# A change to a kernel

A Trainium2 kernel in raw Bass. Each change is traced through the code before it is run; then its result is given, and at the end why.

## The inputs

From the reference program:

~~~python
kernel_name = 'mk_gps_d1_gnn_r8_e12f5e'
~~~

The reference program's inputs, by name, type and shape:

~~~text
x: float32 [1250, 512]
src: int32 [41250]
dst: int32 [41250]
L0_gnn_W_self: float32 [512, 512]
L0_gnn_W_neigh: float32 [512, 512]
L0_gnn_b: float32 [512]
L0_mix_W_qkv: float32 [1536, 512]
L0_mix_b_qkv: float32 [1536]
L0_mix_W_out: float32 [512, 512]
L0_mix_b_out: float32 [512]
L0_ffn_router_w1: float32 [128, 512]
L0_ffn_router_b1: float32 [128]
L0_ffn_router_w2: float32 [8, 128]
L0_ffn_router_b2: float32 [8]
L0_ffn_norm_s_w: float32 [512]
L0_ffn_norm_s_b: float32 [512]
L0_ffn_norm_t_w: float32 [512]
L0_ffn_norm_t_b: float32 [512]
L0_ffn_sp_in_w: float32 [4, 1536, 512]
L0_ffn_sp_in_b: float32 [4, 1536]
L0_ffn_sp_out_w: float32 [4, 512, 512]
L0_ffn_sp_out_b: float32 [4, 512]
L0_ffn_tq_w: float32 [4, 512, 512]
L0_ffn_tq_b: float32 [4, 512]
L0_ffn_tk_w: float32 [4, 512, 512]
L0_ffn_tk_b: float32 [4, 512]
L0_ffn_tv_w: float32 [4, 512, 512]
L0_ffn_tv_b: float32 [4, 512]
L0_ffn_tp_w: float32 [4, 512, 512]
L0_ffn_tp_b: float32 [4, 512]
L0_ffn_cross_in_w: float32 [1536, 512]
L0_ffn_cross_in_b: float32 [1536]
L0_ffn_cross_out_w: float32 [512, 512]
L0_ffn_cross_out_b: float32 [512]
L0_ffn_norm_mlp_w: float32 [512]
L0_ffn_norm_mlp_b: float32 [512]
L0_ffn_mlp_w1: float32 [2048, 512]
L0_ffn_mlp_b1: float32 [2048]
L0_ffn_mlp_w2: float32 [512, 2048]
L0_ffn_mlp_b2: float32 [512]
~~~

## The kernel

This version passes the check below. Parts that the changes do not touch are left out, as marked.

~~~python
import numpy as np
from contextlib import ExitStack
import concourse.bass as bass
from concourse import mybir
F32 = mybir.dt.float32
F32R = mybir.dt.float32r
F16 = mybir.dt.float16
BF16 = mybir.dt.bfloat16
I32 = mybir.dt.int32
ACT = mybir.ActivationFunctionType
ALU = mybir.AluOpType
AX = mybir.AxisListType
NODES, D, HEADS, EXPERTS = 1250, 512, 8, 4
HD = D // HEADS
SCALE = HD ** -0.5
TOK = 125
NT = NODES // TOK
FB = D // 128
NP = 418
TP = 3 * NP
EDGES = 2 * 20000 + NODES
ET = 125
CH = 3
NCH = EDGES // (ET * CH)
EPC = ET * CH
WIN = 32
NW = 40
DH = NT * WIN
WSHIFT = 512
MAGIC = 12582912.0
NEG = -3.0e38
EPS = 1e-5
MLPQ = 4
BLK = FB * 128
V_GNN, V_MIX, V_MIXO = 0, 4, 16
V_SW, V_SB, V_TW, V_TB = 20, 24, 28, 32
V_CIN, V_COUT, V_MW, V_MB, V_M1, V_M2, V_R1 = 36, 48, 52, 56, 60, 76, 80
NVEC = 81
def slots_of(lengths):
    out = []
    for n in lengths:
        out += [r % 3 for r in range(n)]
    return out
STRETCH = [8] + [3] * 4 + [4] + ([3] * 4 + [4]) * 3 + [8] * 4
SLOTS = slots_of(STRETCH)
def since(k):
    for d in range(1, k + 1):
        if SLOTS[k - d] == SLOTS[k]:
            return d
    return None
def since_in_loop(base, length, passes, r):
    return min(since(base + length * i + r) for i in range(passes))
W_GNN, W_MIX, W_MIXO = 0, 8, 20
W_SP, W_TP, W_CR, W_MLP = 24, 40, 56, 72
assert len(SLOTS) == W_MLP + 32
PROBS, PT = 5, 4
ROUTE_STEPS = 10
EDGE_KEYS, EDGE_INSIDE, EDGE_BOUNDS, EDGE_DONE = 9, 21, 25, 28
AGG_OF, AGG_BANK = [0, 2, 3, 4], [0, 0, 3, 0]
RING = 4
OUT_BANK = 4
T_BANK, T_BANKS = 5, 3
AHEAD = 3
def score_plan(causal):
    plan, at = [], 0
    for n in range(2 * NT):
        g = (n % NT) // 2
        width = 2 * TOK * (g + 1) if causal else NODES
        count = -(-width // 512)
        banks = [(at + j) % RING for j in range(count)]
        if count == 3:
            odd = 2 if banks[2] == 0 else 0
            sizes = [418 if j == odd else 416 for j in range(3)]
        elif count == 2:
            sizes = [width // 2 // 2 * 2, width - width // 2 // 2 * 2]
        else:
            sizes = [width]
        first = [sum(sizes[:j]) for j in range(count)]
        pieces = list(zip(banks, first, sizes))
        plan.append((width, pieces))
        at = (at + count) % RING
    return plan
def runs_of(pieces):
    runs = []
    for bank, first, n in pieces:
        if runs and runs[-1][0] + runs[-1][1] == bank and runs[-1][3] == n:
            runs[-1][1] += 1
        else:
            runs.append([bank, 1, first, n])
    return runs
def build(nc, A, out):
    ctx = ExitStack()
    with ctx:
        def sem(name):
            return ctx.enter_context(nc.semaphore(name))
        place = {"end": -(-nc.sbuf_base // 64) * 64}
        def sb(name, shape, dt, pos=None):
            pos = place["end"] if pos is None else pos
            size = 2 if dt in (F16, BF16) else 4
            for s in shape[1:]:
                size *= s
            place["end"] = pos + -(-size // 64) * 64
            assert place["end"] <= nc.sbuf_usable_end, name
            return nc.alloc_sbuf_tensor_at(name, shape, dt, offset=pos)
# ... lines 105 to 111 left out
        pool_tick = sb("pool_tick", [128, 24], F32)
# ... lines 113 to 116 left out
        xa_hi = sb("xa_hi", [128, FB, TP], F32R)
        xa_lo = sb("xa_lo", [128, FB, TP], F32R)
# ... lines 119 to 181 left out
        q_stack = sb("q_stack", [128, 2, TP], F32R, work_at)
        k_hi = sb("k_hi", [128, 2, TP], F32R)
        k_lo = sb("k_lo", [128, 2, TP], F32R)
        v_feat = sb("v_feat", [128, TP], F32)
# ... lines 186 to 191 left out
        ps = ctx.enter_context(nc.psum_tensor("ps", [128, 8, 512], F32))
        d_x1 = nc.dram_tensor("d_x1", [TOK, NT, D], F32, kind="Internal").ap()
        d_xn = nc.dram_tensor("d_xn", [TOK, NT, D], F32, kind="Internal").ap()
        d_xt = nc.dram_tensor("d_xt", [2, 128, FB, TP], F32, kind="Internal").ap()
# ... lines 196 to 204 left out
        s_w_used = sem("s_w_used")
# ... lines 206 to 239 left out
        s_st_xn = sem("s_st_xn")
        s_x_again = sem("s_x_again")
        s_xn_back = sem("s_xn_back")
        s_x1_back = sem("s_x1_back")
        s_xt_st = sem("s_xt_st")
        s_xt_ld = sem("s_xt_ld")
        s_pool_mm = sem("s_pool_mm")
        s_route = sem("s_route")
        s_route_act = sem("s_route_act")
        s_ld_ev = sem("s_ld_ev")
        s_k_hi = sem("s_k_hi")
        s_k_lo = sem("s_k_lo")
        s_k_half = sem("s_k_half")
        s_q_hi = sem("s_q_hi")
        s_q_lo = sem("s_q_lo")
        s_v = sem("s_v")
        s_vtr = sem("s_vtr")
        s_v_hi = sem("s_v_hi")
        s_v_lo = sem("s_v_lo")
        s_score = sem("s_score")
        s_taken = sem("s_taken")
        s_rowmax = sem("s_rowmax")
        s_exp = sem("s_exp")
        s_recip = sem("s_recip")
        s_prob = sem("s_prob")
# ... lines 265 to 290 left out
        GAP = {0: 0, TR2: NT, TR4: 2 * NT}
        TRD = {0: 0, TR2: 12, TR4: 24}
        TB = [(0, 4), (4, 4), (8, 2)]
        ATT = [
            ("sp", W_SP, False), ("tp", W_TP, True), ("cr", W_CR, False)]
        NBATCH = [2 * sum(g + 1 if c else 5 for g in range(5)) for _, _, c in ATT]
        DELAY = [1, 0, 1]
        DELAY_DVE = [0, 0, 0]
        RECIP_AFTER = 1
        PLAN = [score_plan(c) for _, _, c in ATT]
        def before(a, n, of):
            return sum(of(PLAN[a][x][1]) for x in range(n))
        def so_far(a, i, n, of):
            return 4 * sum(before(x, 2 * NT, of) for x in range(a)) + before(a, 2 * NT, of) * i + before(a, n, of)
        runs_in = lambda pieces: len(runs_of(pieces))
        shifts_in = lambda pieces: int(len(runs_of(pieces)) > 1)
        BASE_B = [sum(4 * n for n in NBATCH[:a]) for a in range(3)]
        def batches(a):
            return [(g, b) for g in range(NT) for b in range(g % 5 + 1 if ATT[a][2] else 5)]
# ... lines 310 to 313 left out
            def scored_to(n):
                while scored[0] < min(n, 2 * NT):
                    steps.append(("s", scored[0], None, None))
                    scored[0] += 1
            def transposed(m):
                if m < len(seq):
                    scored_to(2 * seq[m][0] + 2)
                    steps.append(("t", m, *seq[m]))
# ... lines 322 to 351 left out
        def _(sp):
            sp.dma_start(src_i[:, :], A["src"].rearrange("(p e) -> p e", p=NCH)).then_inc(s_ld_edge, 16)
            sp.dma_start(dst_i[:, :], A["dst"].rearrange("(p e) -> p e", p=NCH)).then_inc(s_ld_edge, 16)
            x_dram = A["x"].rearrange("(t p) d -> p t d", p=TOK)
            sp.dma_start(tok_a[:, :, :], x_dram).then_inc(s_ld_x, 16)
            sp.dma_start(vecs[:, :], A["vecs"]).then_inc(s_ld_vec, 16)
            def weights(k, slot, ago, source):
                if ago is not None:
                    sp.wait_ge(s_w_split, k - ago + 1)
                sp.dma_start(w_raw[:, slot, :], source).then_inc(s_w_raw[slot], 16)
            def block_of(name, index):
                return A[name][bass.ds(index, 1), :, :].rearrange("o p n -> (o p) n")
# ... lines 364 to 368 left out
            for j in range(4):
                k = W_MIXO + j
                weights(k, SLOTS[k], since(k), block_of("w_mix", 12 + j))
            sp.wait_ge(s_w_used, W_MIXO)
            sp.dma_start(x_again[:, :, :], x_dram).then_inc(s_x_again, 16)
            sp.wait_ge(s_x1, NT)
            sp.dma_start(router_w1[:, :, :], A["router_w1"]).then_inc(s_ld_router, 16)
            sp.dma_start(router_w2[:, :], A["router_w2"]).then_inc(s_ld_router, 16)
            sp.dma_start(router_b2[:, :], A["router_b2"]).then_inc(s_ld_router, 16)
            sp.dma_start(d_x1, tok_a[:, :, :]).then_inc(s_st, 16)
            sp.wait_ge(s_ln_done, 2 * NT)
            sp.dma_start(d_xn, tok_b[:, :, :]).then_inc(s_st_xn, 16)
            sp.wait_ge(s_route, ROUTE_STEPS)
            e_sp = sp.value_load(route_i[0:1, 0:1], min_val=0, max_val=EXPERTS - 1)
            e_tp = sp.value_load(route_i[0:1, 1:2], min_val=0, max_val=EXPERTS - 1)
            expert_vec = lambda name, e: A[name][bass.ds(e, 1), :, :].rearrange("o p n -> (o p) n")
            sp.dma_start(sp_vecs[:, :], expert_vec("v_sp", e_sp)).then_inc(s_ld_ev, 16)
            sp.dma_start(tp_vecs[:, :], expert_vec("v_tp", e_tp)).then_inc(s_ld_ev, 16)
            for a, (name, base, _) in enumerate(ATT):
                first = {"sp": e_sp * 16, "tp": e_tp * 16, "cr": 0}[name]
                with sp.Fori(0, 4) as i:
                    for r in range(3):
                        weights(base + 3 * i + r, r, since_in_loop(base, 3, 4, r),
                                block_of("w_" + name, first + 4 * r + i))
                if a == 0:
                    sp.wait_ge(s_tr_act, 24)
                    sp.wait_ge(s_tmp, 24)
                    sp.dma_start(d_xt[0], f32(xb_hi[:, :, :])).then_inc(s_xt_st, 16)
                    sp.dma_start(d_xt[1], f32(xb_lo[:, :, :])).then_inc(s_xt_st, 16)
                for j in range(4):
                    k = base + 12 + j
                    weights(k, SLOTS[k], since(k), block_of("w_" + name, first + 12 + j))
                if a == 0:
                    sp.wait_ge(s_w_used, base + 12)
                    sp.wait_ge(s_xt_st, 32)
                    sp.dma_start(f32(xa_hi[:, :, :]), d_xt[0]).then_inc(s_xt_ld, 16)
                    sp.dma_start(f32(xa_lo[:, :, :]), d_xt[1]).then_inc(s_xt_ld, 16)
            sp.wait_ge(s_w_used, W_MLP)
            sp.wait_ge(s_st_xn, 16)
            sp.dma_start(tok_b[:, :, :], d_xn).then_inc(s_xn_back, 16)
            with sp.Fori(0, MLPQ) as i:
                for r in range(8):
                    weights(W_MLP + 8 * i + r, r % 3, since_in_loop(W_MLP, 8, 4, r), block_of("w_mlp", 8 * i + r))
# ... lines 412 to 420 left out
        def _(pool):
            pool.memset(ident[:, :], 0.0).then_inc(s_const, 1)
            pool.wait_ge(s_const, 1)
            pool.affine_select(out=ident[:, :], in_=ident[:, :], compare_op=ALU.not_equal, fill=1.0, base=0,
                               pattern=[[-1, 128]], channel_multiplier=1).then_inc(s_const, 1)
            pool.memset(causal_mask[:, :], 0.0).then_inc(s_const, 1)
            pool.wait_ge(s_const, 3)
            pool.affine_select(out=causal_mask[:, :], in_=causal_mask[:, :], compare_op=ALU.is_ge, fill=NEG, base=TOK,
                               pattern=[[-1, 3 * TOK]], channel_multiplier=1).then_inc(s_const, 1)
            pool.iota(iota_i[:, :], [[1, DH]], base=0, channel_multiplier=0).then_inc(s_const, 1)
            pool.iota(win_i[:, :], [[1, NW]], base=0, channel_multiplier=0).then_inc(s_const, 1)
            pool.iota(chunk_i[:, :], [[0, 1]], base=1, channel_multiplier=1).then_inc(s_const, 1)
            pool.memset(ones[:, :], 1.0).then_inc(s_const, 1)
            def carry_wait(column=20):
                pool.tensor_tensor(pool_tick[:, column:column + 1], pool_tick[:, 21:22], pool_tick[:, 22:23], ALU.add)
            pool.memset(pool_tick[:, :], 0.0).then_inc(s_const, 1)
            pool.wait_ge(s_const, 9)
            def split(k, slot, ago, count):
                pool.wait_ge(s_w_raw[slot], 16 * count)
                if ago is not None:
                    pool.wait_ge(s_w_used, k - ago + 1)
                carry_wait()
                pool.tensor_copy(w_hi[:, slot, :], w_raw[:, slot, :]).then_inc(s_w_hi, 1)
                pool.wait_ge(s_w_hi, k + 1)
                pool.tensor_tensor(w_lo[:, slot, :], w_raw[:, slot, :], f32(w_hi[:, slot, :]), ALU.subtract)\
                    .then_inc(s_w_split, 1)
            def nth(k):
                return SLOTS[:k + 1].count(SLOTS[k])
            def split_at(k):
                split(k, SLOTS[k], since(k), nth(k))
            def split_loop(base, length, i, r):
                per_pass = sum(x % 3 == r % 3 for x in range(length))
                split(base + length * i + r, r % 3, since_in_loop(base, length, 4, r), nth(base + r) + per_pass * i)
# ... lines 454 to 458 left out
            for j in range(4):
                split_at(W_MIXO + j)
            pool.wait_ge(s_x1, NT)
            pool.memset(mean_col[:, :], 1.0 / NODES).then_inc(s_const, 1)
            pool.iota(expert_no_i[:, :], [[0, 2], [1, EXPERTS]], base=-100, channel_multiplier=0).then_inc(s_const, 1)
            for a, (_, base, causal) in enumerate(ATT):
                plan = score_plan(causal)
                for r in range(3):
                    split_at(base + r)
                def prob(n, i):
                    pool.wait_ge(s_recip, 20 * (4 * a + i) + n + 1)
                    carry_wait(n)
                    p = probs[:, n % PROBS, 0:plan[n][0]]
                    pool.tensor_scalar(p, p, stats[:, n % PROBS, 7:8], 1.0, ALU.mult, ALU.mult).then_inc(s_prob, 1)
                with pool.Fori(0, 3) as i:
                    for n in range(10):
                        prob(n, i)
                    for r in range(3):
                        split_loop(base, 3, i + 1, r)
                    for n in range(10, 20):
                        prob(n, i)
                for n in range(10):
                    prob(n, 3)
                for j in range(3):
                    split_at(base + 12 + j)
                for n in range(10, 20):
                    prob(n, 3)
                split_at(base + 15)
            with pool.Fori(0, MLPQ) as i:
                for r in range(8):
                    split_loop(W_MLP, 8, i, r)
        @block.scalar
        def _(act):
            wide = lambda b: ps[:, b:b + 3, 0:NP]
            flat = lambda ap: ap.rearrange("p (a n) -> p a n", a=3)
            act.wait_ge(s_constv, 2)
            def ln_root(n):
                act.wait_ge(s_ln, 8 * n + 3)
                act.activation(ln_r[:, 1, :], ln_r[:, 0, :], ACT.Sqrt).then_inc(s_ln_sqrt, 1)
# ... lines 498 to 525 left out
            for j in range(FB):
                act.wait_ge(s_w_used, W_GNN + 2 * j + 2)
                if j == 0:
                    act.wait_ge(s_agg_dve, 11)
                act.activation(flat(feat[:, j, :]), wide(3 * (j % 2)), ACT.Relu, bias=vecs[:, V_GNN + j:V_GNN + j + 1])\
                    .then_inc(s_gnn, 1)
            with act.Fori(0, 4) as i:
                def mix_in(dst, bank, r, s):
                    act.wait_ge(s_w_used, W_MIX + 3 * i + (r + 1))
                    act.activation(flat(dst[:, :]), wide(bank), ACT.Identity,
                                   bias=vecs[:, bass.ds(V_MIX + 4 * r + i, 1)]).then_inc(s, 1)
                mix_in(mix_k, 0, 0, s_mk)
                mix_in(mix_q, 3, 1, s_mq)
# ... lines 539 to 551 left out
            act.wait_ge(s_pool_mm, 2)
            act.activation(small[:, 4:5], ps[:, 5, 8:9], ACT.Gelu, bias=vecs[:, V_R1:V_R1 + 1]).then_inc(s_route_act, 1)
            act.wait_ge(s_route, 3)
            act.activation(route[:, 16:24], route[:, 0:8], ACT.Exp, bias=route[:, 8:9], accum_out=route[:, 9:10])\
                .then_inc(s_route_act, 1)
            banks_to_feature(TR2, [(xa_hi, V_SW, V_SB), (xb_hi, V_TW, V_TB)])
            for a, (name, base, causal) in enumerate(ATT):
                plan = score_plan(causal)
                bias, b0 = {"sp": (sp_vecs, 0), "tp": (tp_vecs, 0), "cr": (vecs, V_CIN)}[name]
                if a == 0:
                    act.wait_ge(s_ld_ev, 32)
                nb, seq = NBATCH[a], batches(a)
                with act.Fori(0, 4) as i:
                    P = 4 * a + i
                    act.wait_ge(s_w_used, base + 3 * i + 1)
                    for h in range(2):
                        lo, src = 64 * h, 0
                        col = bias[lo:lo + 64, bass.ds(b0 + i, 1)]
                        for half in (h, 1 - h):
                            ins = act.activation(flat(k_hi[64 * half:64 * half + 64, h, :]),
                                                 ps[lo:lo + 64, 0:3, 0:NP], ACT.Identity, bias=col)
                    ins.then_inc(s_k_hi, 1)
                    act.wait_ge(s_w_used, base + 3 * i + 2)
                    for h in range(2):
                        lo = 64 * h
                        ins = act.activation(flat(q_stack[lo:lo + 64, h, :]), ps[lo:lo + 64, 3:6, 0:NP], ACT.Identity,
                                             bias=bias[lo:lo + 64, bass.ds(b0 + 4 + i, 1)])
                    ins.then_inc(s_q_hi, 1)
                    def exps(n):
                        if shifts_in(plan[n][1]):
                            act.wait_ge(s_rowmax, so_far(a, i, n + 1, shifts_in))
                        act.wait_ge(s_taken, so_far(a, i, n + 1, runs_in))
                        p, st = probs[:, n % PROBS, 0:plan[n][0]], stats[:, n % PROBS, :]
                        least = 2 if shifts_in(plan[n][1]) else 0
                        act.activation(p, p, ACT.Exp, scale=-1.0, bias=st[:, least:least + 1],
                                       accum_out=st[:, 4:5]).then_inc(s_exp, 1)
                    def half_out(g):
                        h = g // 5
                        last = max(m for m, (gg, b) in enumerate(seq) if gg == g)
                        act.wait_ge(s_pv, BASE_B[a] + nb * i + (last + 1))
                        if g >= 1:
                            act.wait_ge(s_o, 10 * P + g)
                        act.activation(o_half[64 * h:64 * h + 64, :], ps[64 * (1 - h):64 * (1 - h) + 64, OUT_BANK, 0:2 * TOK],
                                       ACT.Copy).then_inc(s_o_half, 1)
                    exps(0)
                    act.wait_ge(s_w_used, base + 3 * i + 3)
                    act.activation(flat(v_feat[:, :]), wide(5), ACT.Identity,
                                   bias=bias[:, bass.ds(b0 + 8 + i, 1)]).then_inc(s_v, 1)
                    exps(1)
                    for b, (t0, nt) in enumerate(TB):
                        act.wait_ge(s_vtr, 3 * P + (b + 1))
                        src = ps[0:TOK, 6 + b % 2, 0:nt * 128].rearrange("p (t d) -> p t d", d=128)
                        for h in range(2):
                            ins = act.activation(v_tok[:, t0:t0 + nt, h, 64 * h:64 * h + 64],
                                                 src[:, :, 64 * h:64 * h + 64], ACT.Copy)
                        ins.then_inc(s_v_hi, 1)
                    exps(2)
                    exps(3)
                    for what, m, g, b in order_behind(a, DELAY[a]):
                        if what == "s":
# ... lines 612 to 623 left out
                for j in range(FB):
                    if name == "sp":
                        act.wait_ge(s_xt_st, 32)
                        act.wait_ge(s_w_used, base + 12 + j + 1)
                        act.activation(flat(xb_hi[:, j, :]), wide(3 * (j % 2)), ACT.Identity,
                                       bias=sp_vecs[:, 12 + j:13 + j]).then_inc(s_pj_a, 1)
                    elif name == "tp":
                        act.wait_ge(s_pj_d, 4 + 3 * j + 2)
                        act.activation(xa_hi[:, j, :], proj_tmp[:, :], ACT.Copy).then_inc(s_pj_a, 1)
                    else:
                        act.wait_ge(s_w_used, base + 12 + j + 1)
                        act.wait_ge(s_xc_lo, 4 * (a + 1))
                        act.activation(flat(feat[:, j, :]), wide(3 * (j % 2)), ACT.Identity,
                                       bias=vecs[:, V_COUT + j:V_COUT + j + 1]).then_inc(s_pj_a, 1)
            ln_root(3)
            banks_to_feature(TR4, [(xa_hi, V_MW, V_MB)])
# ... lines 640 to 643 left out
            with act.Fori(0, MLPQ) as i:
                for r in range(4):
                    act.wait_ge(s_w_used, W_MLP + 8 * i + (r + 1))
                    if r >= 2:
                        act.wait_ge(s_hid, 4 * i + (r - 1))
                    act.activation(flat(mlp_tmp[:, r % 2, :]), wide(3 * (r % 2)), ACT.Gelu,
                                   bias=vecs[:, bass.ds(V_M1 + 4 * i + r, 1)]).then_inc(s_gelu, 1)
                act.wait_ge(s_hid, 4 * i + 4)
        @block.vector
        def _(dve):
# ... lines 654 to 659 left out
            dve.tensor_copy(identb[:, :], ident[:, :]).then_inc(s_constv, 1)
            def norm(n, src, dst):
                for t in range(NT):
                    ins = dve.bn_stats(ln_stats[:, t, :], src[:, t, :])
# ... lines 664 to 669 left out
                v, r, q, h = (ln_r[:, x, :] for x in range(4))
                dve.tensor_scalar(v, ln_mv[:, :, 1], EPS, None, ALU.add).then_inc(s_ln, 1)
                dve.wait_ge(s_ln_sqrt, n + 1)
                dve.reciprocal(q, r).then_inc(s_ln, 1)
# ... lines 674 to 677 left out
                dve.wait_ge(s_ln, 8 * n + 6)
                dve.tensor_scalar(h, h, -0.5, 1.5, ALU.mult, ALU.add).then_inc(s_ln, 1)
                dve.wait_ge(s_ln, 8 * n + 7)
                dve.tensor_tensor(r, q, h, ALU.mult).then_inc(s_ln, 1)
                dve.wait_ge(s_ln, 8 * n + 8)
                for t in range(NT):
                    dve.tensor_scalar(dst[:, t, :], src[:, t, :], ln_mv[:, t, 0:1], ln_r[:, 1, t:t + 1],
                                      ALU.subtract, ALU.mult).then_inc(s_ln_done, 1)
            def banks_to_feature(base, targets):
                m = base
                for t0, nt in TB:
                    for f in range(FB):
# ... lines 690 to 692 left out
                        if targets[0][2] is None:
                            hi, lo = targets[0][:2]
                            dve.tensor_tensor(lo[:, f, span], src, f32(hi[:, f, span]), ALU.subtract).then_inc(s_tr_dve, 1)
                        else:
                            written = {TR2: 0, TR4: 24}[base] + len(targets) * (m - base)
# ... lines 698 to 713 left out
            def step(ins):
                done[0] += 1
                ins.then_inc(s_edge, 1)
                dve.wait_ge(s_edge, done[0])
# ... lines 718 to 761 left out
            def chunk_rows(w, p):
                n = dve.snap(count, min_val=0, max_val=NCH * NW)
                dve.wait_ge(s_hot_free, n + 1)
                for c in range(CH):
                    row = onehot[:, bass.ds((n % 2) * CH + c, 1), :].rearrange("p o n -> p (o n)")
                    low = low_t[:, bass.ds(p, 1), c:c + 1].rearrange("p o c -> p (o c)")
                    key = key_t[:, bass.ds(p, 1), c:c + 1].rearrange("p o c -> p (o c)")
                    dve.tensor_scalar(row[:, 0:ET], iota_h[0:ET, 0:ET], low, None, ALU.is_equal)
                    ins = dve.tensor_scalar(row[:, ET:ET + DH], iota_h[0:ET, :], win_key[0:ET, bass.ds(w, 1)], key,
                                            ALU.add, ALU.is_equal)
                ins.then_inc(s_hot, 1)
                dve.reg_add(count, count, 1)
# ... lines 774 to 781 left out
            dve.wait_ge(s_agg, 2)
            dve.tensor_scalar(flat(agg_tmp[:, :]), wide(3), 1.0, None, ALU.max).then_inc(s_agg_dve, 1)
            dve.wait_ge(s_agg_dve, 2)
            dve.reciprocal(inv_deg[:, :], agg_tmp[:, :]).then_inc(s_agg_dve, 1)
            for f in range(FB):
# ... lines 787 to 792 left out
                dve.wait_ge(s_agg_act, f + 1)
                dve.tensor_tensor(xb_lo[:, f, :], agg_tmp[:, :], f32(xb_hi[:, f, :]), ALU.subtract).then_inc(s_agg_dve, 1)
            dve.memset(context[:, :], 0.0)
            with dve.Fori(0, 4) as i:
                dve.wait_ge(s_mk, i + 1)
                dve.tensor_reduce(small[:, 0:1], mix_k[:, 0:NODES], AX.X, ALU.max, negate=True).then_inc(s_mmax, 1)
                dve.wait_ge(s_mexp, i + 1)
                dve.reciprocal(small[:, 2:3], small[:, 1:2]).then_inc(s_mrecip, 1)
# ... lines 801 to 811 left out
                one = lambda t: t[:, bass.ds(i, 1), :].rearrange("p o n -> p (o n)")
                dve.tensor_tensor(flat(one(xb_lo)), wide(0), flat(f32(one(xb_hi))), ALU.subtract).then_inc(s_mo_dve, 1)
            for j in range(FB):
                dve.wait_ge(s_w_used, W_MIXO + j + 1)
                dve.scalar_tensor_tensor(flat(feat[:, j, :]), wide(3 * (j % 2)), vecs[:, V_MIXO + j:V_MIXO + j + 1],
                                         flat(feat[:, j, :]), ALU.add, ALU.add).then_inc(s_mixout, 1)
            dve.wait_ge(s_x_again, 16)
            for t in range(NT):
                dve.wait_ge(s_tr, TR1 + t + 1)
                dve.tensor_tensor(tok_a[:, t, :], ps[0:TOK, 6 + t % 2, :], x_again[:, t, :], ALU.add).then_inc(s_x1, 1)
            dve.wait_ge(s_x1, NT)
            dve.memset(f32(xa_hi[:, :, NODES:TP]), 0.0)
# ... lines 824 to 831 left out
            dve.wait_ge(s_ld_router, 48)
            dve.tensor_tensor(route[:, 0:8], ps[0:1, 5, 16:24], router_b2[:, :], ALU.add).then_inc(s_route, 1)
            dve.wait_ge(s_route, 2)
            dve.tensor_reduce(route[:, 8:9], route[:, 0:8], AX.X, ALU.max, negate=True).then_inc(s_route, 1)
            dve.wait_ge(s_route_act, 2)
            dve.reciprocal(route[:, 10:11], route[:, 9:10]).then_inc(s_route, 1)
# ... lines 838 to 852 left out
                .then_inc(s_route, 1)
            dve.wait_ge(s_route, 9)
            dve.tensor_scalar(route_i[:, :], route[:, 56:58], 100.0, None, ALU.add).then_inc(s_route, 1)
            banks_to_feature(TR2, [(xa_hi, xa_lo, V_SW, V_SB), (xb_hi, xb_lo, V_TW, V_TB)])
            for a, (name, base, causal) in enumerate(ATT):
                plan = score_plan(causal)
                bias, b0 = {"sp": (sp_vecs, 0), "tp": (tp_vecs, 0), "cr": (vecs, V_CIN)}[name]
                if a == 0:
                    dve.wait_ge(s_ld_ev, 32)
                nb, seq = NBATCH[a], batches(a)
                with dve.Fori(0, 4) as i:
                    P = 4 * a + i
                    dve.wait_ge(s_k_hi, P + 1)
                    for h in range(2):
                        s = slice(64 * h, 64 * h + 64)
                        ins = dve.scalar_tensor_tensor(flat(k_lo[s, h, :]), ps[s, 0:3, 0:NP],
                                                       bias[s, bass.ds(b0 + i, 1)], flat(f32(k_hi[s, h, :])),
                                                       ALU.add, ALU.subtract)
                    ins.then_inc(s_k_half, 1)
                    dve.wait_ge(s_k_half, P + 1)
                    for h in range(2):
                        s, o = slice(64 * h, 64 * h + 64), slice(64 * (1 - h), 64 * (1 - h) + 64)
                        ins = dve.tensor_copy(k_lo[o, h, :], f32(k_lo[s, h, :]))
                    ins.then_inc(s_k_lo, 1)
                    dve.wait_ge(s_q_hi, P + 1)
                    for h in range(2):
                        s, o = slice(64 * h, 64 * h + 64), slice(64 * (1 - h), 64 * (1 - h) + 64)
                        ins = dve.scalar_tensor_tensor(flat(q_stack[o, h, :]), ps[s, 3:6, 0:NP],
                                                       bias[s, bass.ds(b0 + 4 + i, 1)], flat(f32(q_stack[s, h, :])),
                                                       ALU.add, ALU.subtract)
                    ins.then_inc(s_q_lo, 1)
                    def shift(n):
                        st = stats[:, n % PROBS, :]
                        if n >= PROBS:
                            last = max(m for m, (g, b) in enumerate(seq) if g == (n - PROBS) // 2)
                            dve.wait_ge(s_pt, BASE_B[a] + nb * i + (last + 1))
                        banks = 0
                        for x, (b, nbk, first, w) in enumerate(runs_of(plan[n][1])):
                            banks += nbk
                            dve.wait_ge(s_score, so_far(a, i, n, len) + banks)
                            o = probs[:, n % PROBS, first:first + nbk * w].rearrange("p (b n) -> p b n", b=nbk)
                            dve.tensor_scalar(o, ps[0:TOK, b:b + nbk, 0:w], -SCALE, None, ALU.mult, ALU.min,
                                              accum_out=st[:, x:x + 1]).then_inc(s_taken, 1)
                        if shifts_in(plan[n][1]):
                            dve.wait_ge(s_taken, so_far(a, i, n + 1, runs_in))
                            dve.tensor_tensor(st[:, 2:3], st[:, 0:1], st[:, 1:2], ALU.min).then_inc(s_rowmax, 1)
                    def recip(n):
                        st = stats[:, n % PROBS, :]
                        dve.wait_ge(s_exp, 20 * P + (n + 1))
                        dve.reciprocal(st[:, 7:8], st[:, 4:5]).then_inc(s_recip, 1)
                    def out_tiles(g):
                        s = slice(64 * (g // 5), 64 * (g // 5) + 64)
                        dve.wait_ge(s_o_half, 10 * P + (g + 1))
                        o = feat[s, bass.ds(i, 1), 2 * TOK * (g % 5):2 * TOK * (g % 5 + 1)].rearrange("p o n -> p (o n)")
                        dve.tensor_tensor(o, ps[s, OUT_BANK, 0:2 * TOK], o_half[s, :], ALU.add).then_inc(s_o, 1)
                    shift(0)
                    recip(0)
# ... lines 910 to 923 left out
                    for what, m, g, b in order_behind(a, DELAY_DVE[a]):
# ... lines 925 to 927 left out
                        if what == "t":
# ... lines 929 to 935 left out
                            dve.tensor_tensor(pt_lo[:, m % PT, :], ps[0:TOK, T_BANK + m % T_BANKS, 0:4 * TOK],
                                              f32(pt_hi[:, m % PT, :]), ALU.subtract).then_inc(s_pt_lo, 1)
                        if what == "o":
                            out_tiles(g)
# ... lines 940 to 945 left out
                for j in range(FB):
                    bank = wide(3 * (j % 2))
                    if name == "sp":
                        dve.wait_ge(s_pj_a, j + 1)
                        dve.scalar_tensor_tensor(flat(xb_lo[:, j, :]), bank, sp_vecs[:, 12 + j:13 + j],
                                                 flat(f32(xb_hi[:, j, :])), ALU.add, ALU.subtract).then_inc(s_pj_d, 1)
                    if name == "tp":
                        dve.wait_ge(s_w_used, base + 12 + j + 1)
                        if j:
                            dve.wait_ge(s_pj_d, 4 + 3 * j)
                        dve.scalar_tensor_tensor(flat(proj_tmp[:, :]), bank, tp_vecs[:, 12 + j:13 + j],
                                                 flat(f32(xa_hi[:, j, :])), ALU.add, ALU.add).then_inc(s_pj_d, 1)
                        dve.wait_ge(s_pj_d, 4 + 3 * j + 1)
                        dve.tensor_tensor(proj_tmp[:, :], proj_tmp[:, :], f32(xa_lo[:, j, :]), ALU.add).then_inc(s_pj_d, 1)
                        dve.wait_ge(s_pj_a, 4 + j + 1)
                        dve.tensor_tensor(xa_lo[:, j, :], proj_tmp[:, :], f32(xa_hi[:, j, :]), ALU.subtract)\
                            .then_inc(s_pj_d, 1)
            dve.wait_ge(s_xn_back, 16)
            for t in range(NT):
                dve.wait_ge(s_tr, TR3 + t + 1)
                dve.tensor_tensor(tok_a[:, t, :], ps[0:TOK, 6 + t % 2, :], tok_b[:, t, :], ALU.add).then_inc(s_x1, 1)
            dve.memset(feat[:, :, :], 0.0).then_inc(s_zero, 1)
            dve.wait_ge(s_x1, 2 * NT)
# ... lines 969 to 971 left out
            with dve.Fori(0, MLPQ) as i:
# ... lines 973 to 978 left out
                for r in range(4):
                    dve.wait_ge(s_w_used, W_MLP + 8 * i + (4 + r + 1))
                    f = flat(feat[:, r, :])
                    dve.tensor_tensor(f, wide(3 * (r % 2)), f, ALU.add).then_inc(s_acc, 1)
            dve.wait_ge(s_x1_back, 16)
            for t in range(NT):
                dve.wait_ge(s_tr, TR5 + t + 1)
                dve.tensor_tensor(tok_a[:, t, :], ps[0:TOK, 6 + t % 2, :], tok_a[:, t, :], ALU.add).then_inc(s_sum2, 1)
                dve.wait_ge(s_sum2, t + 1)
                dve.tensor_tensor(tok_b[:, t, :], tok_a[:, t, :], tok_b[:, t, :], ALU.add).then_inc(s_final, 1)
        @block.tensor
        def _(pe):
            def linear(k, slot, x_hi, x_lo, bank, first=True, last=True):
                pe.wait_ge(s_w_split, k + 1)
                parts = ((w_hi, x_hi), (w_hi, x_lo), (w_lo, x_hi))
                for c in range(FB):
                    for n, (w, x) in enumerate(parts):
                        for p in range(3):
                            ins = pe.matmul(ps[:, bank + p, 0:NP], w[:, slot, 128 * c:128 * c + 128],
                                            x[:, c, NP * p:NP * p + NP], start=(first and c == 0 and n == 0),
                                            stop=(last and c == FB - 1 and n == 2))
                ins.then_inc(s_w_used, 1)
            def to_feature(base, norm_no, src):
                m = base
                for t0, nt in TB:
                    pe.wait_ge(s_ln_done, NT * norm_no + t0 + nt)
                    for f in range(FB):
                        if m - base >= 2:
                            pe.wait_ge(s_tr_dve, TRD[base] + (m - base) - 1)
                        for t in range(nt):
                            ins = pe.transpose(ps[:, 6 + m % 2, t * TOK:(t + 1) * TOK],
                                               src[:, t0 + t, 128 * f:128 * f + 128], ident[0:TOK, 0:TOK])
                        ins.then_inc(s_tr, 1)
                        m += 1
            def to_nodes(base, readers, read_base):
                for t in range(NT):
                    if t >= 2:
                        pe.wait_ge(readers, read_base + t - 1)
                    for f in range(FB):
                        ins = pe.transpose(ps[0:TOK, 6 + t % 2, 128 * f:128 * f + 128],
                                           feat[:, f, t * TOK:(t + 1) * TOK], ident[:, :])
                    ins.then_inc(s_tr, 1)
# ... lines 1021 to 1037 left out
            pe.reg_mov(count, 0)
            def chunk_counts(bank, first, last):
                n = pe.snap(count, min_val=0, max_val=NCH * NW)
                pe.wait_ge(s_hot, n + 1)
                for c in range(CH):
                    row = onehot[:, bass.ds((n % 2) * CH + c, 1), :].rearrange("p o n -> p (o n)")
                    ins = pe.matmul(ps[0:ET, bank, 0:DH], row[:, 0:ET], row[:, ET:ET + DH],
                                    start=(first and c == 0), stop=(last and c == CH - 1), skip_group_check=True)
                ins.then_inc(s_hot_free, 1)
                if last:
                    pe.matmul(ps[0:1, 4, 0:1], identb[:, 0:1], identb[:, 0:1], start=True, stop=True).then_inc(s_win, 1)
                pe.reg_add(count, count, 1)
# ... lines 1050 to 1059 left out
            pe.wait_ge(s_win_free, NW + 2)
            def aggregate(f, bank):
                for t in range(NT):
                    for p in range(3):
                        ins = pe.matmul(ps[:, bank + p, 0:NP], tok_a[:, t, 128 * f:128 * f + 128],
                                        adj[:, t, NP * p:NP * p + NP], start=(t == 0), stop=(t == NT - 1))
                ins.then_inc(s_agg, 1)
# ... lines 1067 to 1135 left out
            for a, (name, base, causal) in enumerate(ATT):
# ... lines 1137 to 1143 left out
                    pe.wait_ge(s_pj_d, 4)
                if name == "cr":
                    pe.wait_ge(s_pj_d, 16)
                with pe.Fori(0, 4) as i:
                    P = 4 * a + i
                    linear(base + 3 * i, 0, xa_hi, xa_lo, 0)
                    linear(base + 3 * i + 1, 1, q_hi_src, q_lo_src, 3)
                    def scores(n):
                        h, t = n // NT, n % NT
                        for j, (b, first, w) in enumerate(plan[n][1]):
                            users = [(x, y) for x in range(n) for y, (b0, nbk, _, _) in enumerate(runs_of(plan[x][1]))
                                     if b0 <= b < b0 + nbk]
                            if users:
                                x, y = users[-1]
                                pe.wait_ge(s_taken, so_far(a, i, x, runs_in) + (y + 1))
                            masked = causal and j == len(plan[n][1]) - 1
                            query = q_stack[:, h, t * TOK:(t + 1) * TOK]
                            pe.matmul(ps[0:TOK, b, 0:w], query, k_hi[:, h, first:first + w], start=True, stop=False)
                            if masked:
                                off = TOK * (1 - t % 2)
                                pe.matmul(ps[0:TOK, b, w - 2 * TOK:w], identb[0:TOK, 0:TOK],
                                          causal_mask[:, off:off + 2 * TOK], start=False, stop=False,
                                          skip_group_check=True)
                            pe.matmul(ps[0:TOK, b, 0:w], query, k_lo[:, h, first:first + w], start=False, stop=True)\
                                .then_inc(s_score, 1)
                    pe.wait_ge(s_q_hi, P + 1)
                    pe.wait_ge(s_q_lo, P + 1)
                    linear(base + 3 * i + 2, 2, xa_hi, xa_lo, 5)
                    pe.wait_ge(s_k_lo, P + 1)
                    scores(0)
                    scores(1)
                    for b, (t0, nt) in enumerate(TB):
                        pe.wait_ge(s_v, P + 1)
                        if b == 2:
                            pe.wait_ge(s_v_lo, 3 * P + 1)
                        for t in range(nt):
                            ins = pe.transpose(ps[0:TOK, 6 + b % 2, 128 * t:128 * t + 128],
                                               v_feat[:, (t0 + t) * TOK:(t0 + t + 1) * TOK], ident[:, :])
                        ins.then_inc(s_vtr, 1)
                    scores(2)
                    scores(3)
# ... lines 1185 to 1241 left out
def kernel(**inputs):
# ... lines 1243 to 1245 left out
    def blocks(w):
        o, n = w.shape[-2:]
        w = w.reshape(-1, o // 128, 128, n // 512, 4, 128)
        return w.transpose(0, 1, 3, 5, 4, 2)
    def flat(b):
        return np.ascontiguousarray(b).reshape(-1, 128, BLK)
    def columns(v):
        return np.swapaxes(v.reshape(v.shape[:-1] + (-1, 128)), -1, -2)
    def kqv(w):
        q, k, v = np.split(w, 3, axis=-2)
        return np.concatenate([k, q, v], axis=-2)
    def kqv_b(v):
        q, k, w = np.split(v, 3, axis=-1)
        return np.concatenate([k, q, w], axis=-1)
# ... lines 1260 to 1285 left out
    aps = {n: nc.dram_tensor("in_" + n, a.shape, mybir.dt.from_np(a.dtype), kind="ExternalInput").ap()
           for n, a in arrays.items()}
    out = nc.dram_tensor("out", [NODES, D], F32, kind="ExternalOutput").ap()
# ... lines 1289 to 1292 left out
~~~

## The check

Each version is built for the chip and then run in the instruction-level simulator with its race detector on. The run must end, and the outputs must be finite and agree with the reference within bounds. A version can fail by a data race, a semaphore race, a deadlock, NaN or inf, wrong values, a read of memory that it has not written, or a refusal by the build. The simulator fills memory that was never written with NaN and refuses most reads of bytes that still belong to an earlier tile. The race detector takes semaphore waits and drains, with what follows from them, as order. Queue order serves between TensorE's matmuls and transposes, except in the row-tile case below; on another engine it does not order a compute instruction's write after an earlier compute instruction's read, whatever the distance. It also counts as data races, when nothing orders them, two engines on one PSUM bank and 32-partition quadrant, reads included; two matmuls from different row tiles of one tiling mode into one bank and quadrant; and two Pool instructions in which different Q7 cores both read or both write the same 16 partitions, the cores being counted from each operand's start partition. A wait on an engine's compute instruction covers its earlier compute instructions. Most reads of SBUF or PSUM bytes last written under another tensor's name are refused, padding included.

## Change 1, to the kernel above

~~~diff
--- before.py
+++ after.py
@@ -62,7 +62,7 @@
 T_BANK, T_BANKS = 5, 3
 AHEAD = 3
 def score_plan(causal):
-    plan, at = [], 0
+    plan, at = [], 1
     for n in range(2 * NT):
         g = (n % NT) // 2
         width = 2 * TOK * (g + 1) if causal else NODES
@@ -249,7 +249,8 @@
         s_ld_ev = sem("s_ld_ev")
         s_k_hi = sem("s_k_hi")
         s_k_lo = sem("s_k_lo")
-        s_k_half = sem("s_k_half")
+        s_k_copy = sem("s_k_copy")
+        s_quiet = sem("s_quiet")
         s_q_hi = sem("s_q_hi")
         s_q_lo = sem("s_q_lo")
         s_v = sem("s_v")
@@ -432,7 +433,7 @@
             pool.iota(chunk_i[:, :], [[0, 1]], base=1, channel_multiplier=1).then_inc(s_const, 1)
             pool.memset(ones[:, :], 1.0).then_inc(s_const, 1)
             def carry_wait(column=20):
-                pool.tensor_tensor(pool_tick[:, column:column + 1], pool_tick[:, 21:22], pool_tick[:, 22:23], ALU.add)
+                return pool.tensor_tensor(pool_tick[:, column:column + 1], pool_tick[:, 21:22], pool_tick[:, 22:23], ALU.add)
             pool.memset(pool_tick[:, :], 0.0).then_inc(s_const, 1)
             pool.wait_ge(s_const, 9)
             def split(k, slot, ago, count):
@@ -470,13 +471,33 @@
                     carry_wait(n)
                     p = probs[:, n % PROBS, 0:plan[n][0]]
                     pool.tensor_scalar(p, p, stats[:, n % PROBS, 7:8], 1.0, ALU.mult, ALU.mult).then_inc(s_prob, 1)
+                def copy_k(i):
+                    P, n = 4 * a + i, 0
+                    for ready, part in ((s_k_hi, k_hi), (s_k_lo, k_lo)):
+                        for h in range(2):
+                            s, o = slice(64 * h, 64 * h + 64), slice(64 * (1 - h), 64 * (1 - h) + 64)
+                            pool.wait_ge(ready, 2 * P + (h + 1))
+                            if n == 0:
+                                pool.wait_ge(s_quiet, P + 1)
+                            else:
+                                pool.wait_ge(s_k_copy, 4 * P + n)
+                            pool.tensor_tensor(part[o, h, :], f32(part[s, h, :]), f32(part[s, h, :]), ALU.max)\
+                                .then_inc(s_k_copy, 1)
+                            n += 1
+                    pool.wait_ge(s_k_copy, 4 * P + 4)
+                def quiet():
+                    carry_wait(23).then_inc(s_quiet, 1)
+                quiet()
                 with pool.Fori(0, 3) as i:
+                    copy_k(i)
                     for n in range(10):
                         prob(n, i)
                     for r in range(3):
                         split_loop(base, 3, i + 1, r)
                     for n in range(10, 20):
                         prob(n, i)
+                    quiet()
+                copy_k(3)
                 for n in range(10):
                     prob(n, 3)
                 for j in range(3):
@@ -565,18 +586,14 @@
                     P = 4 * a + i
                     act.wait_ge(s_w_used, base + 3 * i + 1)
                     for h in range(2):
-                        lo, src = 64 * h, 0
-                        col = bias[lo:lo + 64, bass.ds(b0 + i, 1)]
-                        for half in (h, 1 - h):
-                            ins = act.activation(flat(k_hi[64 * half:64 * half + 64, h, :]),
-                                                 ps[lo:lo + 64, 0:3, 0:NP], ACT.Identity, bias=col)
-                    ins.then_inc(s_k_hi, 1)
+                        lo = 64 * h
+                        act.activation(flat(k_hi[lo:lo + 64, h, :]), ps[lo:lo + 64, 0:3, 0:NP], ACT.Identity,
+                                       bias=bias[lo:lo + 64, bass.ds(b0 + i, 1)]).then_inc(s_k_hi, 1)
                     act.wait_ge(s_w_used, base + 3 * i + 2)
                     for h in range(2):
                         lo = 64 * h
-                        ins = act.activation(flat(q_stack[lo:lo + 64, h, :]), ps[lo:lo + 64, 3:6, 0:NP], ACT.Identity,
-                                             bias=bias[lo:lo + 64, bass.ds(b0 + 4 + i, 1)])
-                    ins.then_inc(s_q_hi, 1)
+                        act.activation(flat(q_stack[lo:lo + 64, h, :]), ps[lo:lo + 64, 3:6, 0:NP], ACT.Identity,
+                                       bias=bias[lo:lo + 64, bass.ds(b0 + 4 + i, 1)]).then_inc(s_q_hi, 1)
                     def exps(n):
                         if shifts_in(plan[n][1]):
                             act.wait_ge(s_rowmax, so_far(a, i, n + 1, shifts_in))
@@ -593,10 +610,12 @@
                             act.wait_ge(s_o, 10 * P + g)
                         act.activation(o_half[64 * h:64 * h + 64, :], ps[64 * (1 - h):64 * (1 - h) + 64, OUT_BANK, 0:2 * TOK],
                                        ACT.Copy).then_inc(s_o_half, 1)
+                    act.wait_ge(s_w_used, base + 3 * i + 3)
+                    v_bias = bias[:, bass.ds(b0 + 8 + i, 1)]
+                    act.activation(v_feat[:, 2 * NP:TP], ps[:, 0, 0:NP], ACT.Identity, bias=v_bias)
+                    act.activation(v_feat[:, 0:2 * NP].rearrange("p (a n) -> p a n", a=2), ps[:, 6:8, 0:NP],
+                                   ACT.Identity, bias=v_bias).then_inc(s_v, 1)
                     exps(0)
-                    act.wait_ge(s_w_used, base + 3 * i + 3)
-                    act.activation(flat(v_feat[:, :]), wide(5), ACT.Identity,
-                                   bias=bias[:, bass.ds(b0 + 8 + i, 1)]).then_inc(s_v, 1)
                     exps(1)
                     for b, (t0, nt) in enumerate(TB):
                         act.wait_ge(s_vtr, 3 * P + (b + 1))
@@ -862,25 +881,17 @@
                 nb, seq = NBATCH[a], batches(a)
                 with dve.Fori(0, 4) as i:
                     P = 4 * a + i
-                    dve.wait_ge(s_k_hi, P + 1)
                     for h in range(2):
                         s = slice(64 * h, 64 * h + 64)
-                        ins = dve.scalar_tensor_tensor(flat(k_lo[s, h, :]), ps[s, 0:3, 0:NP],
-                                                       bias[s, bass.ds(b0 + i, 1)], flat(f32(k_hi[s, h, :])),
-                                                       ALU.add, ALU.subtract)
-                    ins.then_inc(s_k_half, 1)
-                    dve.wait_ge(s_k_half, P + 1)
+                        dve.wait_ge(s_k_hi, 2 * P + (h + 1))
+                        dve.scalar_tensor_tensor(flat(k_lo[s, h, :]), ps[s, 0:3, 0:NP], bias[s, bass.ds(b0 + i, 1)],
+                                                 flat(f32(k_hi[s, h, :])), ALU.add, ALU.subtract).then_inc(s_k_lo, 1)
                     for h in range(2):
                         s, o = slice(64 * h, 64 * h + 64), slice(64 * (1 - h), 64 * (1 - h) + 64)
-                        ins = dve.tensor_copy(k_lo[o, h, :], f32(k_lo[s, h, :]))
-                    ins.then_inc(s_k_lo, 1)
-                    dve.wait_ge(s_q_hi, P + 1)
-                    for h in range(2):
-                        s, o = slice(64 * h, 64 * h + 64), slice(64 * (1 - h), 64 * (1 - h) + 64)
-                        ins = dve.scalar_tensor_tensor(flat(q_stack[o, h, :]), ps[s, 3:6, 0:NP],
-                                                       bias[s, bass.ds(b0 + 4 + i, 1)], flat(f32(q_stack[s, h, :])),
-                                                       ALU.add, ALU.subtract)
-                    ins.then_inc(s_q_lo, 1)
+                        dve.wait_ge(s_q_hi, 2 * P + (h + 1))
+                        dve.scalar_tensor_tensor(flat(q_stack[o, h, :]), ps[s, 3:6, 0:NP],
+                                                 bias[s, bass.ds(b0 + 4 + i, 1)], flat(f32(q_stack[s, h, :])),
+                                                 ALU.add, ALU.subtract).then_inc(s_q_lo, 1)
                     def shift(n):
                         st = stats[:, n % PROBS, :]
                         if n >= PROBS:
@@ -994,7 +1005,7 @@
                 for c in range(FB):
                     for n, (w, x) in enumerate(parts):
                         for p in range(3):
-                            ins = pe.matmul(ps[:, bank + p, 0:NP], w[:, slot, 128 * c:128 * c + 128],
+                            ins = pe.matmul(ps[:, (bank + p) % 8, 0:NP], w[:, slot, 128 * c:128 * c + 128],
                                             x[:, c, NP * p:NP * p + NP], start=(first and c == 0 and n == 0),
                                             stop=(last and c == FB - 1 and n == 2))
                 ins.then_inc(s_w_used, 1)
@@ -1153,6 +1164,8 @@
                         for j, (b, first, w) in enumerate(plan[n][1]):
                             users = [(x, y) for x in range(n) for y, (b0, nbk, _, _) in enumerate(runs_of(plan[x][1]))
                                      if b0 <= b < b0 + nbk]
+                            if not users and b == 0:
+                                pe.wait_ge(s_v, P + 1)
                             if users:
                                 x, y = users[-1]
                                 pe.wait_ge(s_taken, so_far(a, i, x, runs_in) + (y + 1))
@@ -1166,10 +1179,10 @@
                                           skip_group_check=True)
                             pe.matmul(ps[0:TOK, b, 0:w], query, k_lo[:, h, first:first + w], start=False, stop=True)\
                                 .then_inc(s_score, 1)
-                    pe.wait_ge(s_q_hi, P + 1)
-                    pe.wait_ge(s_q_lo, P + 1)
-                    linear(base + 3 * i + 2, 2, xa_hi, xa_lo, 5)
-                    pe.wait_ge(s_k_lo, P + 1)
+                    pe.wait_ge(s_k_lo, 2 * P + 2)
+                    linear(base + 3 * i + 2, 2, xa_hi, xa_lo, 6)
+                    pe.wait_ge(s_q_lo, 2 * P + 2)
+                    pe.wait_ge(s_k_copy, 4 * P + 4)
                     scores(0)
                     scores(1)
                     for b, (t0, nt) in enumerate(TB):
~~~

### Trace

1. Hunks in order.
 - `score_plan` starts `at` at 1, which rotates score banks 0-3.
 - `s_k_half` goes; `s_k_copy` and `s_quiet` come.
 - `carry_wait` returns its instruction. Pool gains `copy_k` and `quiet` (`pool_tick` column 23, `k_hi`, `k_lo`).
 - ACT writes one half of `k_hi` per h. `s_k_hi` and `s_q_hi` now count 2 per pass.
 - ACT reads V from banks 6, 7, 0, before `exps(0)`.
 - DVE drops its `k_lo` copy. `s_k_lo` and `s_q_lo` count 2 per pass.
 - `linear` uses `(bank + p) % 8`. `scores` adds an `s_v` wait for bank 0.
 - PE waits `s_k_lo`, runs V at bank 6, then waits `s_q_lo` and `s_k_copy`.

2. Plan, noncausal. n=0 takes banks 1,2,3 and n=1 takes 0,1,2. Sizes stay 418/416/416, or 416/416/418 when the third bank is 0. Every plan has two runs, so `accum_out=st[:, x:x + 1]` uses columns 0 and 1 only, and column 2 stays free for the minimum.

3. Plan, causal. n=0..3 take banks 1,2,3,0; n=4 1,2; n=5 3,0; n=6 1,2; n=7 3,0; n=8 1,2,3; n=9 0,1,2; n=10 3; n=16 3,0; n=19 2,3,0. The 500+500 pieces of n=7 and n=16 now wrap into two runs, where an even start kept them as one. Does any count miss this? `runs_in` and `shifts_in` are computed from the plan. DVE issues `s_rowmax` exactly when `shifts_in` is 1, and `exps` picks `least = 2` on the same test. The masked last piece is always at least 250 wide, so `w - 2 * TOK` is never negative. The rotation is consistent.

4. Semaphore values. In pass P, ACT raises `s_k_hi` to 2P+1 and 2P+2. DVE waits `2 * P + (h + 1)`, and Pool waits the same on `s_k_hi` and `s_k_lo`. `s_k_copy` gains 4 per pass: for P=0 the copies wait on quiet, 1, 2, 3, then Pool waits for 4. For P=11 the final wait is 48. `s_quiet` gets one increment ahead of the loop and three inside, 4 per `a`; copy (a,i) needs 4a+i+1. At a=0, i=0 that is 1; at i=3 it is 4, given by the third trip; at a=1, i=0 it is 5, given by the next `quiet()`. All are reachable.

5. Is Pool safe between Q7 cores? A copy reads partitions 0-63 and writes 64-127, so counted from the output's start, cores 0-3 write partitions that full-width instructions give to cores 4-7. The Trainium skill's GPSIMD page says consecutive Pool instructions are no barrier between cores, and that a semaphore wait on the producer is needed. Before the first copy, `pool.wait_ge(s_quiet, P + 1)` waits on a full-width instruction issued after every `prob` and `split`. Between copies stands `s_k_copy`, and after the last `pool.wait_ge(s_k_copy, 4 * P + 4)` precedes the next `carry_wait`. Every neighbour pair is fenced.

6. Operands. `pool_tick` has 24 columns, so 23 exists; columns 21 and 22 were zeroed. The Pool inputs are SBUF, both starting at the same partition, and no PSUM is touched. `max(x, x)` of values already rounded to F32R returns them. Slot h ends with the real half in `s` and the duplicate in `o`, as before, for both `k_hi` and `k_lo`, across all 1254 columns.

7. Write-after-read on `k_hi`/`k_lo`. ACT's next write of `k_hi` waits `s_w_used` at base+3i+1. That matmul follows the previous pass's scores, which followed PE's wait `s_k_copy, 4 * P + 4`; Pool's reads are therefore over. DVE's `k_lo` write follows `s_k_hi`. Pool's writes of `o` follow the same chain, so the previous scores have finished reading. `v_feat` and `q_stack` are likewise guarded by `s_w_used` on later matmuls.

8. V linear on banks 6,7,0. Bank 0 held K, read by ACT and DVE. `pe.wait_ge(s_k_lo, 2 * P + 2)` covers DVE, and DVE's own `s_k_hi` wait covers ACT. Do banks 6 and 7 still have readers from the previous pass's P transposes or `banks_to_feature`? Those precede K extraction on both queues, and a wait on an engine's compute instruction covers its earlier compute instructions, so the same wait closes them even though PE's `s_q_lo` wait moved later and its `s_q_hi` wait is gone. DVE and ACT may still read banks 3-5 for Q meanwhile; V no longer writes bank 5.

9. Shared banks between ACT and DVE. While DVE reads `ps[0:64, 0:3]` at h=0, ACT may read `ps[64:128, 0:3]`: quadrants 0-1 against 2-3. The PSUM page of the Trainium skill makes bank × quadrant the unit of collision, and different quadrants run clean. The Q pair has the same shape. Bytes of `q_stack`: DVE h=0 writes partitions 64-127 of slot 0, while ACT h=1 writes slot 1. They are disjoint.

10. Scores against the remaining readers. Banks 1 and 2 were K, closed by `s_k_lo`. Bank 3 was Q, closed by `s_q_lo, 2 * P + 2`, which carries `s_q_hi`. Bank 0 now holds V's third part: noncausal n=1 and causal n=3 are its first users, and both hit `if not users and b == 0: pe.wait_ge(s_v, P + 1)`. `s_v` sits on ACT's second V activation, so the first, which reads bank 0, is covered. Later users wait `s_taken`. Transposes into banks 6 and 7 wait `s_v`; banks 4 and 5 are released by `s_q_lo`.

11. V layout. Bank 6 gives columns 0-417, bank 7 gives 418-835, bank 0 gives 836-1253, written to `v_feat[:, 0:2 * NP]` and `v_feat[:, 2 * NP:TP]`. All 1254 columns are written.

12. Could the new waits close a cycle? PE's `scores(1)` waits for ACT's V, which needs only the V linear. That needs `s_k_lo`, hence K on ACT, and a weight split that Pool made before `copy_k(i)`. ACT reaches V before `exps(0)`, so it waits on no score. Pool's copies need only ACT, DVE and itself, and `prob(0)` comes after. With `exps(0)` left ahead of V the noncausal order would still run, because n=0 avoids bank 0. No cycle forms.

13. New DVE order. Its `q_stack` writes read only the `s` half, and `shift(0)` writes `probs` after `s_score`, behind the earlier PE reads. The removed `s_k_half` wait served only the removed copy. Does any printed line still name it? None does.

14. Left out: the PE pass end, `order_behind`, and DVE lines around the V split. Whether they wait on rescaled semaphores cannot be read here; the printed waits are all rescaled.

15. Weighing: the riskiest new access is the scores' write to bank 0 while ACT may read V there, closed by the `s_v` wait; next is the half-shifted Pool copy, closed by `s_quiet` and `s_k_copy`. No fault was found in printed lines, so the forecast is a pass, with the unseen lines and wrapped causal runs as residual risk.

Verdict before the run: it passes the check (chance of passing: 85 in 100).

### Result

The version was refused by the build.

~~~text
AssertionError: tensor_tensor on nc.gpsimd: max with in0 dt.float32, in1 dt.float32 and out dt.float32r has no Pool-engine datapath: with a floating-point out the Pool engine runs only pow, or add, subtract and mult on floating-point inputs (neuron-cc: NCC_IBIR766 "the Pool engine only supports pow/add/subtract/mult for float TensorTensor", or NCC_IXCG966 / NCC_IXCG083 when in0 is a 32- or 64-bit integer); use nc.vector.tensor_tensor
  line 1302, in kernel: build(nc, aps, out)
  line 421, in build: @block.gpsimd
  line 492, in _: copy_k(i)
  line 484, in copy_k: pool.tensor_tensor(part[o, h, :], f32(part[s, h, :]), f32(part[s, h, :]), ALU.max)\
~~~

## Trying a fix

The build refuses `pool.tensor_tensor(part[o, h, :], f32(part[s, h, :]), f32(part[s, h, :]), ALU.max)`, reached from `copy_k(i)`. In a `tensor_tensor` with a floating-point output the Pool engine runs only pow, or add, subtract and mult on floating-point inputs; here both inputs are float32, the output is float32r and the operation is `max`. The change set this off when it moved the half-shifted duplicates of `k_hi` and `k_lo` to Pool and wrote each as `max(x, x)`. A repair can supply a plain move that Pool can run, with the same partitions, semaphore and rounding. `tensor_copy` does this: `split` already uses it on Pool from `w_raw` to F32R `w_hi`. Moving the work to the vector engine, as the message suggests, would undo the change's aim. The other printed Pool `tensor_tensor` calls use `ALU.add` or `ALU.subtract`.

~~~diff
--- before.py
+++ after.py
@@ -482,5 +482,5 @@
                             else:
                                 pool.wait_ge(s_k_copy, 4 * P + n)
-                            pool.tensor_tensor(part[o, h, :], f32(part[s, h, :]), f32(part[s, h, :]), ALU.max)\
+                            pool.tensor_copy(part[o, h, :], f32(part[s, h, :]))\
                                 .then_inc(s_k_copy, 1)
                             n += 1
~~~

The copy has no arithmetic operation to refuse and keeps the values already rounded in the source half. Its `s_k_copy` increment stays, so 4 per pass and every wait remain valid, and the fences around the shifted halves are unchanged. The refusal came before any simulation, so a race or a count in left-out lines could still show, notably around the rotated score banks or V in bank 0. The printed waits cover those, which favours a pass. Chance of passing: 86 in 100.

The patched version passed the check.

The run confirms that Pool accepts `tensor_copy` into `F32R` slices and that the whole passes, races and values included; the patched version was not run on a chip. The patch cures the fault for the check and gives up no part of the change: the duplicates stay on Pool with their `s_quiet` and `s_k_copy` waits. No run tested those waits, or the rotated banks, alone, so none is proven necessary. No other printed Pool call needs mending.

## Why change 1 failed

The build's rule decides the case: an operation must be one that its engine can run for the given operand dtypes, whatever the values are. That the maximum of a value with itself is that value does not help. Before the change neither duplicate came under Pool's limit, because ACT wrote both halves of `k_hi` with `activation` and DVE duplicated `k_lo` with `tensor_copy`.

On a chip. The build refuses this version, so no program exists and nothing reaches a chip.

The trace in hindsight. Step 6 went wrong. It closed the operand question with "The Pool inputs are SBUF, both starting at the same partition, and no PSUM is touched", and added that `max(x, x)` returns the values. That tested memory, alignment and arithmetic, but assumed that Pool has a floating-point `max` for two tensors. The engine, the operation and the `F32R` operands all stood in printed lines; the list of operations that decides the case came with the build's message.

Step 5 reasoned that every neighbour pair was fenced, and step 12 that no cycle forms. The refused version could test neither. The patched version keeps those waits and passed, which agrees with both steps.

Step 15 ranked bank 0 and the half-shifted copy as the riskiest accesses and did not name the new operation. Its forecast of a pass was false, and it placed the residual risk in unseen lines and wrapped causal runs, while the fault stood in a printed line.

To carry over. When a change adds a Pool `tensor_tensor` or gives it a new ALU operation, check that operation with the input and output dtypes against what Pool can run, before tracing order; for floating-point outputs the message admits pow, and add, subtract and mult on floating-point inputs.
